# A change to a kernel

A Trainium2 kernel in raw Bass. Each change is traced through the code before it is run; then its result is given, and at the end why.

## The inputs

From the reference program:

~~~python
kernel_name = 'mk_seq_postln_d1_jaxref_r8_ede411'
_drawn_inputs = setup_inputs
def setup_inputs(seed: int=0):
    np.random.seed(seed)
    _w = jnp.asarray
    def _L0_attn_setup():
        import jax, jax.numpy as jnp
        import numpy as np
        IN_FEATURES = 256
        HEAD_NUM = 64
        D = IN_FEATURES // HEAD_NUM
        SCALE = float(np.sqrt(D))
        key = jax.random.key(seed)
        ks = jax.random.split(key, 9)
        F = IN_FEATURES
        x = jax.random.normal(ks[0], (4, 128, F), dtype=jnp.float32)
        w = lambda k: jax.random.normal(k, (F, F), dtype=jnp.float32) * 0.02
        b = lambda k: jax.random.normal(k, (F,), dtype=jnp.float32) * 0.01
        return {'x': x, 'Wq': w(ks[1]), 'bq': b(ks[2]), 'Wk': w(ks[3]), 'bk': b(ks[4]), 'Wv': w(ks[5]), 'bv': b(ks[6]), 'Wo': w(ks[7]), 'bo': b(ks[8])}
    _L0_attn_in = _L0_attn_setup()
    def _L0_ffn_setup():
        import jax, jax.numpy as jnp
        import numpy as np
        GROUP_SIZE = 64
        def ternary_quant(w_fp32, g=GROUP_SIZE):
            w = w_fp32.astype(jnp.bfloat16)
            w_g = w.reshape(-1, g)
            scale = jnp.clip(jnp.mean(jnp.abs(w_g), axis=-1, keepdims=True), 1e-08, None)
            q = jnp.clip(jnp.round(w_g / scale), -1, 1)
            w_hat = (q * scale).reshape(w.shape)
            return w + jax.lax.stop_gradient(w_hat - w)
        def rms_norm(x):
            eps = jnp.finfo(x.dtype).eps.astype(jnp.float32)
            xf = x.astype(jnp.float32)
            inv = jax.lax.rsqrt(jnp.mean(xf * xf, axis=-1, keepdims=True) + eps)
            return (xf * inv).astype(x.dtype)
        key = jax.random.key(seed)
        k1, k2, k3 = jax.random.split(key, 3)
        B, S, D = (2, 256, 256)
        H = 4 * D
        x = jax.random.normal(k1, (B, S, D), dtype=jnp.float32).astype(jnp.bfloat16)
        w_gate_up = jax.random.normal(k2, (2 * H, D), dtype=jnp.float32) * 0.02
        w_proj = jax.random.normal(k3, (D, H), dtype=jnp.float32) * 0.02
        return {'x': x, 'w_gate_up': w_gate_up, 'w_proj': w_proj}
    _L0_ffn_in = _L0_ffn_setup()
    _d = {'L0_attn_x': _L0_attn_in['x'], 'L0_attn_Wq': _L0_attn_in['Wq'], 'L0_attn_bq': _L0_attn_in['bq'], 'L0_attn_Wk': _L0_attn_in['Wk'], 'L0_attn_bk': _L0_attn_in['bk'], 'L0_attn_Wv': _L0_attn_in['Wv'], 'L0_attn_bv': _L0_attn_in['bv'], 'L0_attn_Wo': _L0_attn_in['Wo'], 'L0_attn_bo': _L0_attn_in['bo'], 'L0_ffn_w_gate_up': _L0_ffn_in['w_gate_up'], 'L0_ffn_w_proj': _L0_ffn_in['w_proj']}
    _x0 = _d['L0_attn_x']
    _d['L0_attn_x'] = jax.random.normal(jax.random.fold_in(jax.random.key(seed), 1), (4, 256, 256), dtype=_x0.dtype)
    del _x0
    return _d
def setup_inputs(seed=0):
    import zlib
    import numpy as np
    out = dict(_drawn_inputs(seed))
    spreads = {}
    factors = {'L0_attn_Wq': 8.0,
     'L0_attn_bq': 8.0,
     'L0_attn_Wk': 8.0,
     'L0_attn_bk': 64.0,
     'L0_attn_Wv': 7.458,
     'L0_attn_bv': 8.0,
     'L0_attn_Wo': 6.632,
     'L0_attn_bo': 26.852}
    for name, (base, spread) in spreads.items():
        noise = np.random.default_rng([zlib.crc32(name.encode()), seed]).standard_normal(out[name].shape)
        drawn = base * np.exp(spread * noise) if base else spread * noise
        out[name] = jnp.asarray(drawn.astype(out[name].dtype))
    for name, factor in factors.items():
        out[name] = (out[name] * factor).astype(out[name].dtype)
    return out
~~~

## The kernel

This version passes the check below.

~~~python
from contextlib import ExitStack
import numpy as np
import concourse.bass as bass
from concourse import mybir
ALU = mybir.AluOpType
ACT = mybir.ActivationFunctionType
AX_X = mybir.AxisListType.X
F32 = mybir.dt.float32
F32R = mybir.dt.float32r
BF16 = mybir.dt.bfloat16
U16 = mybir.dt.uint16
P = 128
BANK = 512
LN_EPS = 1e-5
RMS_EPS = float(np.finfo(np.float32).eps)
SCALE_FLOOR = 1e-8
GROUP = 64
SIGN_BIT, MAGNITUDE_BITS, BF16_TWO = 0x8000, 0x7FFF, 0x4000
def post_norm_layer(nc: bass.Bass, x, xT, wq, bq, wk, bk, wv, bv, wo, bo, w_gu, w_proj, out):
    B, S, F = x.shape
    ROWS = B * S
    TILES = ROWS // P
    FK = F // P
    ST = S // P
    HEADS = 4
    HD = F // HEADS
    STEPS = B * HEADS
    GU_CHUNKS = w_gu.shape[1]
    PR_CHUNKS = w_proj.shape[1] * F // BANK
    CHUNKS = GU_CHUNKS + PR_CHUNKS
    H = GU_CHUNKS * BANK // FK // 2
    UNITS = H // S
    G = B * UNITS
    WARM_UP = 7
    SCORE_SCALE = 1.0 / float(np.sqrt(HEADS))
    with ExitStack() as ctx:
        def sb(name, shape, dt):
            return ctx.enter_context(nc.sbuf_tensor(name, shape, dt))
        def sem(name):
            return ctx.enter_context(nc.semaphore(name))
        x_T = sb("x_T", [P, FK, ROWS], F32)
        x_rows = sb("x_rows", [P, TILES, F], F32)
        wq_s, wk_s, wv_s, wo_s = (sb(n, [P, FK, F], F32) for n in ("wq_s", "wk_s", "wv_s", "wo_s"))
        bq_s, bk_s = (sb(n, [P, FK], F32) for n in ("bq_s", "bk_s"))
        bq_half = sb("bq_half", [P, FK], F32)
        bv_s = sb("bv_s", [P, 2, F], F32)
        bo_s = sb("bo_s", [P, 2, F], F32)
        q_T = sb("q_T", [P, FK, ROWS], F32)
        k_T = sb("k_T", [P, FK, ROWS], F32)
        v_rows = sb("v_rows", [P, TILES, F], F32)
        probs = sb("probs", [P, 4, ST, S], F32)
        probs_T = sb("probs_T", [P, 4, ST, S], F32)
        feats_T = sb("feats_T", [P, 2, FK, S], F32)
        x1_pre = sb("x1_pre", [P, ST, F], F32)
        x1_rows = sb("x1_rows", [P, TILES, F], F32)
        x1T_hi = sb("x1T_hi", [P, FK, ROWS], F32R)
        x1T_lo = sb("x1T_lo", [P, FK, ROWS], F32R)
        neg_max = sb("neg_max", [P, STEPS, ST], F32)
        row_sum = sb("row_sum", [P, STEPS, ST], F32)
        inv_sum = sb("inv_sum", [P, STEPS, ST], F32)
        w_raw = sb("w_raw", [P, GU_CHUNKS, BANK], F32)
        w_bf = sb("w_bf", [P, CHUNKS, BANK], BF16)
        w_abs = sb("w_abs", [P, CHUNKS, BANK], BF16)
        w_half = sb("w_half", [P, CHUNKS, BANK], BF16)
        s_half = sb("s_half", [P, 2, 2, BANK], BF16)
        w_tern = sb("w_tern", [P, 4, 2, BANK], BF16)
        w_fin = sb("w_fin", [P, CHUNKS, BANK], F32R)
        table_load = sb("table_load", [P, 1], F32)
        ident = sb("ident", [P, P], F32)
        group_mean = sb("group_mean", [P, P], BF16)
        ones = sb("ones", [P, 1], F32)
        half_pow = sb("half_pow", [P, 2], F32)
        ln1_stats = sb("ln1_stats", [P, TILES, 6], F32)
        ln1_mv = sb("ln1_mv", [P, TILES, 2], F32)
        ln1_ve = sb("ln1_ve", [P, TILES], F32)
        ln1_rstd = sb("ln1_rstd", [P, TILES], F32)
        h = q_T[:, 0, :].rearrange("p (a n) -> p a n", a=2)
        h_square = w_raw[:, 0:UNITS, :]
        square_sum = w_raw[:, UNITS, :]
        square_fold = w_raw[:, UNITS + 1, 0:S]
        hT_hi = sb("hT_hi", [P, 2, BANK], F32R)
        hT_lo = sb("hT_lo", [P, 2, BANK], F32R)
        rms_ve = sb("rms_ve", [P, TILES], F32)
        rms_inv = sb("rms_inv", [P, TILES], F32)
        z = k_T[:, 0, :].rearrange("p (a t n) -> p a t n", a=2, t=ST)
        ln2_stats = sb("ln2_stats", [P, TILES, 6], F32)
        ln2_mv = sb("ln2_mv", [P, TILES, 2], F32)
        ln2_ve = sb("ln2_ve", [P, TILES], F32)
        ln2_rstd = sb("ln2_rstd", [P, TILES], F32)
        out_rows = x_rows
        bank = [ctx.enter_context(nc.psum_tensor(f"bank{i}", [P, BANK], F32)) for i in range(8)]
        proj_bank = bank[0:2]
        score_bank = bank[2:4]
        trans_bank = bank[4:6]
        feat_bank = bank[6]
        attn_bank = bank[7]
        y_bank = [bank[4:6], bank[6:8]]
        out_bank = [attn_bank] * (B - 1) + [feat_bank]
        in_xT = [sem("in_xT0"), sem("in_xT1")]
        in_xT_rest = sem("in_xT_rest")
        in_wq = [sem("in_wq0"), sem("in_wq1")]
        in_wk, in_wv, in_wo = sem("in_wk"), sem("in_wv"), sem("in_wo")
        in_bias = sem("in_bias")
        in_bv, in_bo, in_x = sem("in_bv"), sem("in_bo"), sem("in_x")
        in_w = [sem(f"in_w{i}") for i in range(3)]
        consts = sem("consts")
        table_loaded = sem("table_loaded")
        mean_ready = sem("mean_ready")
        bq_ready = sem("bq_ready")
        xbo_ready = sem("xbo_ready")
        proj_ready = sem("proj_ready")
        qk_ready = sem("qk_ready")
        v_ready = sem("v_ready")
        scores_ready = sem("scores_ready")
        max_ready = sem("max_ready")
        exp_done = sem("exp_done")
        inv_ready = sem("inv_ready")
        norm_done = sem("norm_done")
        pt_ready = sem("pt_ready")
        pt_taken = sem("pt_taken")
        pv_done = sem("pv_done")
        feats_ready = sem("feats_ready")
        attn_ready = sem("attn_ready")
        x1_pre_ready = sem("x1_pre_ready")
        ln1_seq = sem("ln1_seq")
        ln1_pow = sem("ln1_pow")
        x1_ready = sem("x1_ready")
        x1T_ready = sem("x1T_ready")
        x1T_hi_ready = sem("x1T_hi_ready")
        x1T_lo_ready = sem("x1T_lo_ready")
        wb_ready = sem("wb_ready")
        bits_ready = sem("bits_ready")
        scale_read = sem("scale_read")
        scale_ready = sem("scale_ready")
        mask_ready = sem("mask_ready")
        tern_ready = sem("tern_ready")
        ste_seq = sem("ste_seq")
        w_final = sem("w_final")
        gate_ready = sem("gate_ready")
        up_ready = sem("up_ready")
        silu_done = sem("silu_done")
        h_ready = sem("h_ready")
        hi_ready = sem("hi_ready")
        lo_ready = sem("lo_ready")
        sq_ready = sem("sq_ready")
        sum_seq = sem("sum_seq")
        ss_ready = sem("ss_ready")
        down_done = sem("down_done")
        rms_seq = sem("rms_seq")
        rms_pow = sem("rms_pow")
        z_ready = sem("z_ready")
        ln2_seq = sem("ln2_seq")
        ln2_pow = sem("ln2_pow")
        out_ready = sem("out_ready")
        stored = sem("stored")
        PAIRS = CHUNKS // 2
        plan = {-1: [("q", 0, 0), ("k", 0, 0), ("q", 0, 1)], 0: [("k", 0, 1)], 1: [("v", 0, 0)],
                4: [("v", 0, 1)], 5: [("q", 1, 0)], 6: [("k", 1, 0)], 8: [("q", 1, 1)], 9: [("k", 1, 1)],
                10: [("v", 1, 0)], 12: [("v", 1, 1)]}
        BF16_STEP = [0, 2, 4, 6, 8, 10]
        MEAN_STEP = [3, 5, 7, 9, 11, 13]
        for q, n in enumerate(MEAN_STEP):
            for u in range(2):
                plan[n + u] = plan.get(n + u, []) + [("scale", 2 * q + u, 0)]
        PV_STEP = [5, 7, 9, 11, 13, 15, 16, 17]
        FEATS_STEP = [8, 12, 16, 18]
        OUT_STEP = [9, 13, 18, 19]
        NORM1_STEP = [10, 15, 19, 20]
        X1T_STEP = [12, 17, 20, 21]
        uses, fill = [], {}
        for n in sorted(plan):
            fill[n] = range(len(uses), len(uses) + len(plan[n]))
            uses += plan[n]
        freed, counts = [], {"qk": 0, "v": 0, "scale": 0}
        for kind, _, _ in uses:
            which = "qk" if kind in "qk" else kind
            counts[which] += 1
            freed.append(({"qk": qk_ready, "v": v_ready, "scale": scale_read}[which], counts[which]))
        GU_BLOCKS = BANK // P
        def squares_read(g):
            return 4 * (g // UNITS) + max(1, g % UNITS)
        def use_of(kind, a, i):
            return uses.index((kind, a, i))
        def qk_value(kind, half, ct):
            return freed[use_of(kind, half, ct)][1]
        def sum_of_squares(b):
            return y_bank[b % 2][0][:, F:F + ST] if b < B - 1 else proj_bank[0][:, 0:ST]
        block = ctx.enter_context(nc.Block())
        @block.sync
        def _(sp):
            halfs = [slice(0, ROWS // 2), slice(ROWS // 2, ROWS)]
            for k in range(FK):
                sp.dma_start(x_T[:, k, halfs[0]], xT[:, k, halfs[0]]).then_inc(in_xT[k], 16)
            sp.dma_start(wk_s[:, :, :], wk.rearrange("(k p) n -> p k n", p=P)).then_inc(in_wk, 16)
            for i in range(2):
                sp.dma_start(bv_s[:, i, :], bv.partition_broadcast(P)).then_inc(in_bv, 16)
            sp.dma_start(w_raw[:, 0:4, :], w_gu[:, 0:4, :]).then_inc(in_w[0], 16)
            sp.dma_start(x_T[:, :, halfs[1]], xT[:, :, halfs[1]]).then_inc(in_xT_rest, 16)
            sp.dma_start(w_raw[:, 4:8, :], w_gu[:, 4:8, :]).then_inc(in_w[1], 16)
            sp.dma_start(wo_s[:, :, :], wo.rearrange("(k p) n -> p k n", p=P)).then_inc(in_wo, 16)
            sp.dma_start(x_rows[:, :, :], x.rearrange("b (t p) f -> p (b t) f", p=P)).then_inc(in_x, 16)
            for i in range(2):
                sp.dma_start(bo_s[:, i, :], bo.partition_broadcast(P)).then_inc(in_bo, 16)
            sp.wait_ge(wb_ready, 2)
            sp.dma_start(w_raw[:, 0:4, :].rearrange("p c n -> p (c n)"),
                         w_proj.rearrange("p k d -> p (k d)")).then_inc(in_w[2], 16)
            y_dram = out.rearrange("b (t p) f -> (b t) p f", p=P)
            for i in range(TILES):
                sp.wait_ge(out_ready, i + 1)
                sp.dma_start(y_dram[i], out_rows[:, i, :]).then_inc(stored, 16)
            sp.wait_ge(stored, 16 * TILES)
        @block.scalar
        def _(act):
            for k in range(FK):
                act.dma_start(wq_s[:, k, :], wq[k * P:(k + 1) * P, :]).then_inc(in_wq[k], 16)
            act.dma_start(bq_s[:, :], bq).then_inc(in_bias, 16)
            act.dma_start(bk_s[:, :], bk).then_inc(in_bias, 16)
            act.dma_start(wv_s[:, :, :], wv.rearrange("(k p) n -> p k n", p=P)).then_inc(in_wv, 16)
            def take_qk(p):
                kind, half, ct = uses[p]
                act.wait_ge(proj_ready, p + 1)
                cols = slice(half * BANK, half * BANK + BANK)
                if kind == "q":
                    act.activation(q_T[:, ct, cols], proj_bank[p % 2][:, :], ACT.Identity,
                                   bias=bq_half[:, ct:ct + 1], scale=SCORE_SCALE).then_inc(qk_ready, 1)
                else:
                    act.activation(k_T[:, ct, cols], proj_bank[p % 2][:, :], ACT.Identity,
                                   bias=bk_s[:, ct:ct + 1]).then_inc(qk_ready, 1)
            def exponentials(n):
                act.wait_ge(max_ready, n + 1)
                if n >= 4:
                    act.wait_ge(pt_ready, n - 3)
                for st in range(ST):
                    act.activation(probs[:, n % 4, st, :], score_bank[n % 2][:, st * S:(st + 1) * S],
                                   ACT.Exp, bias=neg_max[:, n, st:st + 1],
                                   accum_out=row_sum[:, n, st:st + 1]).then_inc(exp_done, 1)
            def take_pt(n):
                act.wait_ge(pt_ready, n + 1)
                if n >= 4:
                    act.wait_ge(pv_done, n // 2 - 1)
                act.copy(probs_T[:, n % 4, :, :].rearrange("p k s -> p (k s)"),
                         trans_bank[n % 2][:, :]).then_inc(pt_taken, 1)
            def take_feats(b):
                act.wait_ge(pv_done, 2 * b + 2)
                if b >= 2:
                    act.wait_ge(attn_ready, b - 1)
                act.copy(feats_T[:, b % 2, :, :].rearrange("p k s -> p (k s)"),
                         feat_bank[:, :]).then_inc(feats_ready, 1)
            def split_x1T(b):
                act.wait_ge(x1T_ready, b + 1)
                act.copy(x1T_hi[:, :, b * S:(b + 1) * S],
                         out_bank[b][:, :].rearrange("p (k s) -> p k s", k=FK)).then_inc(x1T_hi_ready, 1)
            def weights_bf16(q):
                act.wait_ge(in_w[q // 2], 16)
                c = 2 * q % GU_CHUNKS
                act.copy(w_bf[:, 2 * q:2 * q + 2, :], w_raw[:, c:c + 2, :]).then_inc(wb_ready, 1)
            def take_scale(p):
                c = uses[p][1]
                act.wait_ge(proj_ready, p + 1)
                if c >= 4:
                    act.wait_ge(tern_ready, c // 2 - 1)
                act.mul(s_half[:, c // 2 % 2, c % 2, :], proj_bank[p % 2][:, :], 0.5).then_inc(scale_read, 1)
            def silu(g):
                act.wait_ge(gate_ready, g + 1)
                if g >= 2:
                    act.wait_ge(lo_ready, g - 1)
                    act.wait_ge(sq_ready, g - 1)
                act.activation(h[:, g % 2, :], proj_bank[g % 2][:, :], ACT.Silu).then_inc(silu_done, 1)
            def round_h(g):
                act.wait_ge(h_ready, g + 1)
                if g >= 2:
                    act.wait_ge(down_done, ST * (g - 1))
                act.copy(hT_hi[:, g % 2, :], h[:, g % 2, :]).then_inc(hi_ready, 1)
            def squares(g):
                if g >= UNITS:
                    act.wait_ge(sum_seq, squares_read(g - UNITS))
                elif g == 0:
                    act.wait_ge(wb_ready, PAIRS)
                act.activation(h_square[:, g % UNITS, :], h[:, g % 2, :], ACT.Square).then_inc(sq_ready, 1)
            act.wait_ge(mean_ready, 2)
            act.activation(table_load[0:GROUP, :], group_mean[0:GROUP, 0:1], ACT.Exp).then_inc(table_loaded, 1)
            act.wait_ge(in_bias, 32)
            act.wait_ge(bq_ready, 1)
            for n in range(STEPS + G):
                g = n - STEPS
                for p in fill.get(n - 1, ()):
                    if uses[p][0] == "scale":
                        take_scale(p)
                    elif uses[p][0] in "qk":
                        take_qk(p)
                if 0 <= n - 3 < STEPS - 2:
                    take_pt(n - 3)
                if n in BF16_STEP:
                    weights_bf16(BF16_STEP.index(n))
                if n in FEATS_STEP:
                    take_feats(FEATS_STEP.index(n))
                if n - 1 in X1T_STEP and n - 1 < STEPS:
                    split_x1T(X1T_STEP.index(n - 1))
                if n < STEPS:
                    exponentials(n)
                if 0 <= g < G:
                    silu(g)
                if g == 0:
                    take_pt(STEPS - 2)
                    take_pt(STEPS - 1)
                if n in X1T_STEP and g >= 0:
                    split_x1T(X1T_STEP.index(n))
                if 0 <= g < G:
                    round_h(g)
                    squares(g)
        @block.vector
        def _(dve):
            dve.memset(group_mean[:, :], 0.0).then_inc(mean_ready, 1)
            dve.wait_ge(mean_ready, 1)
            for g in range(P // GROUP):
                part = slice(g * GROUP, (g + 1) * GROUP)
                dve.memset(group_mean[part, part], 1.0 / GROUP).then_inc(mean_ready, 1)
            dve.memset(w_tern[:, 0, 0, :], 0.0).then_inc(mean_ready, 1)
            dve.wait_ge(in_bias, 32)
            dve.tensor_scalar(bq_half[:, :], bq_s[:, :], SCORE_SCALE, None, ALU.mult).then_inc(bq_ready, 1)
            def take_v(p):
                _, half, i = uses[p]
                t = half * (TILES // 2) + 2 * i
                dve.wait_ge(proj_ready, p + 1)
                dve.wait_ge(in_bv, 32)
                dve.tensor_tensor(v_rows[:, t:t + 2, :].rearrange("p t n -> p (t n)"), proj_bank[p % 2][:, :],
                                  bv_s[:, :, :].rearrange("p t n -> p (t n)"), ALU.add).then_inc(v_ready, 1)
            def row_max(n):
                dve.wait_ge(scores_ready, n + 1)
                dve.tensor_reduce(neg_max[:, n, :], score_bank[n % 2][:, :].rearrange("p (t s) -> p t s", t=ST),
                                  AX_X, ALU.max, negate=True).then_inc(max_ready, 1)
            def normalise(n):
                dve.wait_ge(exp_done, 2 * n + 2)
                dve.reciprocal(inv_sum[:, n, :], row_sum[:, n, :]).then_inc(inv_ready, 1)
                dve.wait_ge(inv_ready, n + 1)
                for st in range(ST):
                    pr = probs[:, n % 4, st, :]
                    dve.tensor_scalar(pr, pr, inv_sum[:, n, st:st + 1], None, ALU.mult).then_inc(norm_done, 1)
            def weight_bits(q, part):
                cs = slice(2 * q, 2 * q + 2)
                wb = w_bf[:, cs, :]
                if part == 0:
                    dve.wait_ge(wb_ready, q + 1)
                    dve.tensor_scalar(w_abs[:, cs, :].bitcast(U16), wb.bitcast(U16), MAGNITUDE_BITS, None,
                                      ALU.bitwise_and).then_inc(bits_ready, 1)
                elif part == 1:
                    dve.wait_ge(bits_ready, 3 * q + 1)
                    dve.tensor_scalar(wb.bitcast(U16), wb.bitcast(U16), SIGN_BIT, BF16_TWO,
                                      ALU.bitwise_and, ALU.bitwise_or).then_inc(bits_ready, 1)
                    dve.tensor_scalar(w_half[:, cs, :], w_abs[:, cs, :], 0.5, None,
                                      ALU.mult).then_inc(bits_ready, 1)
            def ternary(q, part):
                cs = slice(2 * q, 2 * q + 2)
                sh, t = s_half[:, q % 2, :, :], w_tern[:, q % 4, :, :]
                if part == 0:
                    dve.wait_ge(scale_read, 2 * q + 2)
                    dve.tensor_scalar(sh, sh, SCALE_FLOOR_BF16 / 2, None, ALU.max).then_inc(scale_ready, 1)
                elif part == 1:
                    dve.wait_ge(scale_ready, q + 1)
                    if q >= 4:
                        dve.wait_ge(w_final, q - 3)
                    dve.tensor_tensor(t, w_abs[:, cs, :], sh, ALU.is_gt).then_inc(mask_ready, 1)
                else:
                    dve.wait_ge(mask_ready, q + 1)
                    dve.tensor_tensor(t, t, sh, ALU.mult).then_inc(tern_ready, 1)
            def norm1(b):
                ts = range(b * ST, (b + 1) * ST)
                dve.wait_ge(attn_ready, b + 1)
                dve.wait_ge(xbo_ready, b + 1)
                if b >= 1:
                    dve.wait_ge(x1_ready, ST * b)
                dve.tensor_tensor(x1_pre[:, :, :].rearrange("p t n -> p (t n)"), out_bank[b][:, :],
                                  x_rows[:, b * ST:(b + 1) * ST, :].rearrange("p t n -> p (t n)"),
                                  ALU.add).then_inc(x1_pre_ready, 1)
                dve.wait_ge(x1_pre_ready, b + 1)
                for st, t in enumerate(ts):
                    dve.bn_stats(ln1_stats[:, t, :], x1_pre[:, st, :]).then_inc(ln1_seq, 1)
                for st, t in enumerate(ts):
                    dve.wait_ge(ln1_seq, 5 * b + 1 + st)
                    dve.bn_aggr(ln1_mv[:, t, :], ln1_stats[:, t, :]).then_inc(ln1_seq, 1)
                dve.wait_ge(ln1_seq, 5 * b + 4)
                dve.tensor_scalar(ln1_ve[:, b * ST:(b + 1) * ST], ln1_mv[:, b * ST:(b + 1) * ST, 1],
                                  LN_EPS, None, ALU.add).then_inc(ln1_seq, 1)
            def norm1_apply(b):
                dve.wait_ge(ln1_pow, b + 1)
                for st in range(ST):
                    t = b * ST + st
                    dve.tensor_scalar(x1_rows[:, t, :], x1_pre[:, st, :], ln1_mv[:, t, 0:1],
                                      ln1_rstd[:, t:t + 1], ALU.subtract, ALU.mult).then_inc(x1_ready, 1)
            def split_x1T(b):
                dve.wait_ge(x1T_hi_ready, b + 1)
                dve.tensor_tensor(x1T_lo[:, :, b * S:(b + 1) * S],
                                  out_bank[b][:, :].rearrange("p (k s) -> p k s", k=FK),
                                  x1T_hi[:, :, b * S:(b + 1) * S].bitcast(F32),
                                  ALU.subtract).then_inc(x1T_lo_ready, 1)
            def gated(g):
                dve.wait_ge(silu_done, g + 1)
                dve.wait_ge(up_ready, g + 1)
                dve.tensor_tensor(h[:, g % 2, :], score_bank[g % 2][:, :], h[:, g % 2, :],
                                  ALU.mult).then_inc(h_ready, 1)
            def rest_of_h(g):
                dve.wait_ge(hi_ready, g + 1)
                if g >= 2:
                    dve.wait_ge(down_done, ST * (g - 1))
                dve.tensor_tensor(hT_lo[:, g % 2, :], h[:, g % 2, :], hT_hi[:, g % 2, :].bitcast(F32),
                                  ALU.subtract).then_inc(lo_ready, 1)
            def mean_square(b):
                dve.wait_ge(ss_ready, b + 1)
                dve.tensor_scalar(rms_ve[:, b * ST:(b + 1) * ST], sum_of_squares(b), 1.0 / H, RMS_EPS,
                                  ALU.mult, ALU.add).then_inc(rms_seq, 1)
            def add_ffn(b):
                dve.wait_ge(rms_pow, b + 1)
                if b >= 2:
                    dve.wait_ge(out_ready, ST * (b - 1))
                for st in range(ST):
                    t = b * ST + st
                    dve.wait_ge(down_done, ST * (UNITS * (b + 1) - 1) + st + 1)
                    dve.scalar_tensor_tensor(out=z[:, b % 2, st, :], in0=y_bank[b % 2][st][:, 0:F],
                                             scalar=rms_inv[:, t:t + 1], in1=x1_rows[:, t, :],
                                             op0=ALU.mult, op1=ALU.add).then_inc(z_ready, 1)
            def norm2(b):
                ts = range(b * ST, (b + 1) * ST)
                for st, t in enumerate(ts):
                    dve.wait_ge(z_ready, t + 1)
                    dve.bn_stats(ln2_stats[:, t, :], z[:, b % 2, st, :]).then_inc(ln2_seq, 1)
                for st, t in enumerate(ts):
                    dve.wait_ge(ln2_seq, 5 * b + 1 + st)
                    dve.bn_aggr(ln2_mv[:, t, :], ln2_stats[:, t, :]).then_inc(ln2_seq, 1)
                dve.wait_ge(ln2_seq, 5 * b + 4)
                dve.tensor_scalar(ln2_ve[:, b * ST:(b + 1) * ST], ln2_mv[:, b * ST:(b + 1) * ST, 1],
                                  LN_EPS, None, ALU.add).then_inc(ln2_seq, 1)
            def norm2_apply(b):
                dve.wait_ge(ln2_pow, b + 1)
                for st in range(ST):
                    t = b * ST + st
                    dve.tensor_scalar(out_rows[:, t, :], z[:, b % 2, st, :], ln2_mv[:, t, 0:1],
                                      ln2_rstd[:, t:t + 1], ALU.subtract, ALU.mult).then_inc(out_ready, 1)
            for n in range(STEPS + G + UNITS + 1):
                g = n - STEPS
                tern = [q for q in range(PAIRS) if n == MEAN_STEP[q] + 2]
                bits = [q for q in range(PAIRS) if n - 1 == BF16_STEP[q]]
                if n - 1 in X1T_STEP and n - 1 < STEPS:
                    split_x1T(X1T_STEP.index(n - 1))
                if n < STEPS:
                    row_max(n)
                if 1 <= n <= STEPS:
                    normalise(n - 1)
                if n in NORM1_STEP and g >= 0:
                    norm1(NORM1_STEP.index(n))
                if g == 0:
                    norm1_apply(1)
                if g >= UNITS + 2 and g % UNITS == 2:
                    mean_square(g // UNITS - 1)
                if g >= UNITS + 3 and g % UNITS == 3:
                    norm2(g // UNITS - 1)
                if g >= 2 * UNITS and g % UNITS == 0:
                    norm2_apply(g // UNITS - 2)
                if 0 <= g < G:
                    gated(g)
                for q in tern:
                    ternary(q, 0)
                for q in bits:
                    weight_bits(q, 0)
                for q in tern:
                    ternary(q, 1)
                for q in bits:
                    weight_bits(q, 1)
                for q in tern:
                    ternary(q, 2)
                for p in fill.get(n, ()):
                    if uses[p][0] == "v":
                        take_v(p)
                if n == X1T_STEP[0] - 1:
                    norm1_apply(0)
                if n in NORM1_STEP[0:2]:
                    norm1(NORM1_STEP.index(n))
                if n in X1T_STEP and g >= 0:
                    split_x1T(X1T_STEP.index(n))
                if n in NORM1_STEP and g >= 0:
                    norm1_apply(NORM1_STEP.index(n))
                if g >= UNITS + 2 and g % UNITS == 2:
                    add_ffn(g // UNITS - 1)
                if 0 <= g < G:
                    rest_of_h(g)
        @block.gpsimd
        def _(pool):
            pool.memset(ident[:, :], 0.0).then_inc(consts, 1)
            pool.memset(half_pow[:, :], -0.5).then_inc(consts, 1)
            pool.memset(ones[:, :], 1.0).then_inc(consts, 1)
            pool.wait_ge(consts, 3)
            pool.affine_select(out=ident[:, :], in_=ident[:, :], compare_op=ALU.not_equal, fill=1.0,
                               base=0, pattern=[[-1, P]], channel_multiplier=1).then_inc(consts, 1)
            def add_bo(b):
                xs = x_rows[:, b * ST:(b + 1) * ST, :]
                pool.tensor_tensor(xs, xs, bo_s[:, :, :], ALU.add).then_inc(xbo_ready, 1)
            def straight_through(q, part):
                cs = slice(2 * q, 2 * q + 2)
                t = w_tern[:, q % 4, :, :]
                if part == 0:
                    pool.wait_ge(tern_ready, q + 1)
                    pool.wait_ge(bits_ready, 3 * q + 3)
                    pool.tensor_tensor(t, t, w_half[:, cs, :], ALU.subtract).then_inc(ste_seq, 1)
                elif part == 1:
                    pool.wait_ge(ste_seq, 2 * q + 1)
                    pool.tensor_tensor(t, t, w_half[:, cs, :], ALU.add).then_inc(ste_seq, 1)
                else:
                    pool.wait_ge(ste_seq, 2 * q + 2)
                    pool.tensor_tensor(w_fin[:, cs, :], t, w_bf[:, cs, :], ALU.mult).then_inc(w_final, 1)
            def ln1_power(b):
                pool.wait_ge(ln1_seq, 5 * b + 5)
                pool.tensor_tensor(ln1_rstd[:, b * ST:(b + 1) * ST], ln1_ve[:, b * ST:(b + 1) * ST],
                                   half_pow[:, 0:ST], ALU.pow).then_inc(ln1_pow, 1)
            pool.wait_ge(in_x, 16)
            pool.wait_ge(in_bo, 32)
            add_bo(0)
            for q in range(PAIRS):
                straight_through(q, 0)
                straight_through(q, 1)
                if q == 2:
                    ln1_power(0)
                straight_through(q, 2)
                if q == 4:
                    ln1_power(1)
                if q + 1 < B:
                    add_bo(q + 1)
            def sum_squares(b, u):
                pool.wait_ge(sq_ready, UNITS * b + u + 1)
                if u == 1:
                    if b >= 1:
                        pool.wait_ge(sum_seq, 4 * b)
                    pool.tensor_tensor(square_sum[:, :], h_square[:, 0, :], h_square[:, 1, :],
                                       ALU.add).then_inc(sum_seq, 1)
                else:
                    pool.wait_ge(sum_seq, 4 * b + u - 1)
                    pool.tensor_tensor(square_sum[:, :], square_sum[:, :], h_square[:, u, :],
                                       ALU.add).then_inc(sum_seq, 1)
            def fold_squares(b, steps):
                pool.wait_ge(sum_seq, 4 * b + steps)
                if b >= 1:
                    pool.wait_ge(ss_ready, b)
                pool.tensor_tensor(square_fold[:, :], square_sum[:, 0:S], square_sum[:, S:2 * S],
                                   ALU.add).then_inc(sum_seq, 1)
            def rms_power(b):
                pool.wait_ge(rms_seq, b + 1)
                pool.tensor_tensor(rms_inv[:, b * ST:(b + 1) * ST], rms_ve[:, b * ST:(b + 1) * ST],
                                   half_pow[:, 0:ST], ALU.pow).then_inc(rms_pow, 1)
            def ln2_power(b):
                pool.wait_ge(ln2_seq, 5 * b + 5)
                pool.tensor_tensor(ln2_rstd[:, b * ST:(b + 1) * ST], ln2_ve[:, b * ST:(b + 1) * ST],
                                   half_pow[:, 0:ST], ALU.pow).then_inc(ln2_pow, 1)
            for b in range(B):
                if b >= 1:
                    rms_power(b - 1)
                sum_squares(b, 1)
                if b == 0:
                    ln1_power(2)
                sum_squares(b, 2)
                if b == 0:
                    ln1_power(3)
                if b >= 1:
                    ln2_power(b - 1)
                if b < B - 1:
                    sum_squares(b, 3)
                    fold_squares(b, 3)
                else:
                    fold_squares(b, 2)
            rms_power(B - 1)
            ln2_power(B - 1)
        @block.tensor
        def _(pe):
            def fill_bank(p):
                kind, a, i = uses[p]
                if p >= 2:
                    pe.wait_ge(*freed[p - 2])
                ps = proj_bank[p % 2]
                if kind == "scale":
                    pe.wait_ge(bits_ready, 3 * (a // 2) + 1)
                    last = pe.matmul(ps[:, :], group_mean[:, :], w_abs[:, a, :], start=True, stop=True)
                elif kind == "v":
                    for u in range(2):
                        t = a * (TILES // 2) + 2 * i + u
                        for k in range(FK):
                            last = pe.matmul(ps[:, u * F:(u + 1) * F], x_T[:, k, t * P:(t + 1) * P],
                                             wv_s[:, k, :], start=(k == 0), stop=(k == FK - 1))
                else:
                    w = wq_s if kind == "q" else wk_s
                    for k in range(FK):
                        if p == 0:
                            pe.wait_ge(in_xT[k], 16)
                            pe.wait_ge(in_wq[k], 16)
                        last = pe.matmul(ps[:, :], w[:, k, i * P:(i + 1) * P],
                                         x_T[:, k, a * BANK:(a + 1) * BANK], start=(k == 0), stop=(k == FK - 1))
                last.then_inc(proj_ready, 1)
            def scores(n):
                b, hd = n // HEADS, n % HEADS
                half, ct = b // 2, hd // 2
                part = slice(HD * (hd % 2), HD * (hd % 2) + HD)
                pe.wait_ge(qk_ready, qk_value("k", half, ct))
                if n >= 2:
                    pe.wait_ge(exp_done, 2 * (n - 1))
                for st in range(ST):
                    last = pe.matmul(score_bank[n % 2][:, st * S:(st + 1) * S],
                                     q_T[part, ct, b * S + st * P:b * S + (st + 1) * P],
                                     k_T[part, ct, b * S:(b + 1) * S], start=True, stop=True)
                last.then_inc(scores_ready, 1)
            def transposes(n):
                pe.wait_ge(norm_done, 2 * n + 2)
                if n >= 2:
                    pe.wait_ge(pt_taken, n - 1)
                for k in range(ST):
                    for st in range(ST):
                        last = pe.transpose(trans_bank[n % 2][:, k * S + st * P:k * S + (st + 1) * P],
                                            probs[:, n % 4, st, k * P:(k + 1) * P], ident[:, :])
                last.then_inc(pt_ready, 1)
            def weighted_values(m):
                b, ct = m // 2, m % 2
                pe.wait_ge(pt_taken, 2 * m + 2)
                pe.wait_ge(v_ready, b + 1)
                if ct == 0 and b >= 1:
                    pe.wait_ge(feats_ready, b)
                for k in range(ST):
                    for u in range(2):
                        col = (2 * ct + u) * HD
                        last = pe.matmul(feat_bank[u * HD:(u + 1) * HD, ct * S:(ct + 1) * S],
                                         v_rows[:, b * ST + k, col:col + HD], probs_T[:, (2 * m + u) % 4, k, :],
                                         start=(k == 0), stop=(k == ST - 1))
                last.then_inc(pv_done, 1)
            def attention_out(b):
                pe.wait_ge(feats_ready, b + 1)
                if b == 0:
                    pe.wait_ge(in_wo, 16)
                elif b < B - 1:
                    pe.wait_ge(x1T_lo_ready, b)
                for st in range(ST):
                    for k in range(FK):
                        last = pe.matmul(out_bank[b][:, st * F:(st + 1) * F],
                                         feats_T[:, b % 2, k, st * P:(st + 1) * P], wo_s[:, k, :],
                                         start=(k == 0), stop=(k == FK - 1))
                last.then_inc(attn_ready, 1)
            def transpose_x1(b):
                pe.wait_ge(x1_ready, ST * (b + 1))
                for k in range(FK):
                    for st in range(ST):
                        last = pe.transpose(out_bank[b][:, k * S + st * P:k * S + (st + 1) * P],
                                            x1_rows[:, b * ST + st, k * P:(k + 1) * P], ident[:, :])
                last.then_inc(x1T_ready, 1)
            def gate_up(g):
                b, u = g // UNITS, g % UNITS
                j = u * ST // GU_BLOCKS
                pe.wait_ge(x1T_lo_ready, b + 1)
                for gu, ps, ready in ((0, proj_bank[g % 2], gate_ready), (1, score_bank[g % 2], up_ready)):
                    if b == 0:
                        pe.wait_ge(w_final, 2 * j + gu + 1)
                    if g == 0 and gu == 0:
                        pe.wait_ge(scale_read, CHUNKS)
                    elif g == 0:
                        pe.wait_ge(exp_done, 2 * STEPS)
                    elif g >= 2:
                        pe.wait_ge(silu_done if gu == 0 else h_ready, g - 1)
                    for v in range(ST):
                        cols = slice((u * ST + v) % GU_BLOCKS * P, (u * ST + v) % GU_BLOCKS * P + P)
                        for k in range(FK):
                            for part in (x1T_lo, x1T_hi):
                                last = pe.matmul(ps[:, v * S:(v + 1) * S], w_fin[:, 4 * j + 2 * gu + k, cols],
                                                 part[:, k, b * S:(b + 1) * S],
                                                 start=(k == 0 and part is x1T_lo),
                                                 stop=(k == FK - 1 and part is x1T_hi))
                    last.then_inc(ready, 1)
            def down(g):
                b, u = g // UNITS, g % UNITS
                if b >= 2 and u == 0:
                    pe.wait_ge(z_ready, ST * (b - 1))
                elif g == 0:
                    pe.wait_ge(pt_taken, STEPS)
                elif g == UNITS:
                    pe.wait_ge(feats_ready, B)
                    pe.wait_ge(x1T_lo_ready, B)
                if b == 0:
                    pe.wait_ge(w_final, GU_CHUNKS // 2 + u // 2 + 1)
                pe.wait_ge(lo_ready, g + 1)
                for st in range(ST):
                    for v in range(ST):
                        for part in (hT_lo, hT_hi):
                            last = pe.matmul(y_bank[b % 2][st][:, 0:F],
                                             part[:, g % 2, v * S + st * P:v * S + (st + 1) * P],
                                             w_fin[:, GU_CHUNKS + u, v * F:(v + 1) * F],
                                             start=(u == 0 and v == 0 and part is hT_lo),
                                             stop=(u == UNITS - 1 and v == ST - 1 and part is hT_hi))
                    last.then_inc(down_done, 1)
            def row_squares(b):
                if b < B - 1:
                    pe.wait_ge(sum_seq, 4 * b + 4)
                    parts = [square_fold]
                else:
                    pe.wait_ge(sum_seq, 4 * b + 3)
                    pe.wait_ge(sq_ready, G)
                    parts = [square_fold] + [h_square[:, UNITS - 1, v * S:(v + 1) * S] for v in range(ST)]
                for st in range(ST):
                    for i, part in enumerate(parts):
                        last = pe.matmul(sum_of_squares(b)[:, st:st + 1], part[:, st * P:(st + 1) * P],
                                         ones[:, :], start=(i == 0), stop=(i == len(parts) - 1))
                last.then_inc(ss_ready, 1)
            pe.wait_ge(mean_ready, 2 + P // GROUP)
            for i in range(WARM_UP):
                pe.matmul(attn_bank[:, :], group_mean[:, :], w_tern[:, 0, 0, :], start=True, stop=True)
            for p in fill[-1]:
                if p == 1:
                    pe.wait_ge(in_wk, 16)
                fill_bank(p)
            for n in range(STEPS + G + 2):
                g = n - STEPS
                if n < STEPS:
                    scores(n)
                if 0 <= g < G:
                    gate_up(g)
                if n in PV_STEP and g < 0:
                    weighted_values(PV_STEP.index(n))
                for p in fill.get(n, ()):
                    if p == use_of("v", 0, 0):
                        pe.wait_ge(in_wv, 16)
                    if p == use_of("q", 1, 0):
                        pe.wait_ge(in_xT_rest, 16)
                    if p == use_of("scale", 0, 0):
                        pe.wait_ge(mean_ready, 1 + P // GROUP)
                    fill_bank(p)
                if n == 2:
                    pe.wait_ge(consts, 4)
                if 0 <= n - 2 < STEPS and n - 2 != STEPS - 1:
                    transposes(n - 2)
                if g == 0:
                    transposes(STEPS - 1)
                if n in PV_STEP and g >= 0:
                    weighted_values(PV_STEP.index(n))
                if n in OUT_STEP:
                    attention_out(OUT_STEP.index(n))
                if n in X1T_STEP:
                    transpose_x1(X1T_STEP.index(n))
                if g == G + 1:
                    row_squares(B - 1)
                if g >= 2:
                    down(g - 2)
                if UNITS < g < G and g % UNITS == 1:
                    row_squares(g // UNITS - 1)
def _bf16(value):
    bits = int(np.float32(value).view(np.uint32))
    bits = (bits + 0x7FFF + ((bits >> 16) & 1)) & 0xFFFF0000
    return float(np.uint32(bits).view(np.float32))
SCALE_FLOOR_BF16 = _bf16(SCALE_FLOOR)
def kernel(L0_attn_x, L0_attn_Wq, L0_attn_bq, L0_attn_Wk, L0_attn_bk, L0_attn_Wv, L0_attn_bv, L0_attn_Wo,
           L0_attn_bo, L0_ffn_w_gate_up, L0_ffn_w_proj):
    import numpy as _np
    import concourse.bacc as _bacc
    from concourse import mybir as _mybir
    from concourse.bass_utils import run_bass_kernel_spmd as _run
    x = _np.ascontiguousarray(L0_attn_x)
    B, S, F = x.shape
    xT = _np.ascontiguousarray(x.reshape(B * S, F // 128, 128).transpose(2, 1, 0))
    gu = _np.asarray(L0_ffn_w_gate_up)
    H = gu.shape[0] // 2
    gu = gu.reshape(2, H // 512, 512, F // 128, 128).transpose(4, 1, 0, 3, 2)
    gu = _np.ascontiguousarray(gu.reshape(128, -1, 512))
    pr = _np.ascontiguousarray(_np.asarray(L0_ffn_w_proj).reshape(F, H // 128, 128).transpose(2, 1, 0))
    bq, bk = (_np.asarray(a).reshape(F // 128, 128).T for a in (L0_attn_bq, L0_attn_bk))
    arrays = {"x": x, "xT": xT, "wq": L0_attn_Wq, "bq": bq, "wk": L0_attn_Wk, "bk": bk,
              "wv": L0_attn_Wv, "bv": L0_attn_bv, "wo": L0_attn_Wo, "bo": L0_attn_bo, "w_gu": gu, "w_proj": pr}
    arrays = {f"in_{n}_dram": _np.ascontiguousarray(a) for n, a in arrays.items()}
    nc = _bacc.Bacc("TRN2", target_bir_lowering=False, num_devices=1)
    args = [nc.dram_tensor(n, a.shape, _mybir.dt.from_np(a.dtype), kind="ExternalInput").ap()
            for n, a in arrays.items()]
    out = nc.dram_tensor("out_0_dram", (B, S, F), _mybir.dt.float32, kind="ExternalOutput").ap()
    post_norm_layer(nc, *args, out)
    r = _run(nc, [arrays], core_ids=[0])
    return r.results[0]["out_0_dram"]
~~~

## The check

Each version is built for the chip and then run in the instruction-level simulator with its race detector on. The run must end, and the outputs must be finite and agree with the reference within bounds. A version can fail by a data race, a semaphore race, a deadlock, NaN or inf, wrong values, a read of memory that it has not written, or a refusal by the build. The simulator fills memory that was never written with NaN and refuses most reads of bytes that still belong to an earlier tile.

## Change 1, to the kernel above

~~~diff
--- before.py
+++ after.py
@@ -165,7 +165,7 @@
         PV_STEP = [5, 7, 9, 11, 13, 15, 16, 17]
         FEATS_STEP = [8, 12, 16, 18]
         OUT_STEP = [9, 13, 18, 19]
-        NORM1_STEP = [10, 15, 19, 20]
+        NORM1_STEP = [10, 16, 19, 20]
         X1T_STEP = [12, 17, 20, 21]
         uses, fill = [], {}
         for n in sorted(plan):
@@ -294,10 +294,10 @@
                     weights_bf16(BF16_STEP.index(n))
                 if n in FEATS_STEP:
                     take_feats(FEATS_STEP.index(n))
-                if n - 1 in X1T_STEP and n - 1 < STEPS:
-                    split_x1T(X1T_STEP.index(n - 1))
                 if n < STEPS:
                     exponentials(n)
+                if n in X1T_STEP and g < 0:
+                    split_x1T(X1T_STEP.index(n))
                 if 0 <= g < G:
                     silu(g)
                 if g == 0:
@@ -439,16 +439,14 @@
                 g = n - STEPS
                 tern = [q for q in range(PAIRS) if n == MEAN_STEP[q] + 2]
                 bits = [q for q in range(PAIRS) if n - 1 == BF16_STEP[q]]
-                if n - 1 in X1T_STEP and n - 1 < STEPS:
-                    split_x1T(X1T_STEP.index(n - 1))
                 if n < STEPS:
                     row_max(n)
-                if 1 <= n <= STEPS:
+                if 1 <= n < STEPS:
                     normalise(n - 1)
+                if n == X1T_STEP[0] - 1:
+                    norm1_apply(0)
                 if n in NORM1_STEP and g >= 0:
                     norm1(NORM1_STEP.index(n))
-                if g == 0:
-                    norm1_apply(1)
                 if g >= UNITS + 2 and g % UNITS == 2:
                     mean_square(g // UNITS - 1)
                 if g >= UNITS + 3 and g % UNITS == 3:
@@ -463,6 +461,8 @@
                     weight_bits(q, 0)
                 for q in tern:
                     ternary(q, 1)
+                if n == STEPS - 1:
+                    normalise(n)
                 for q in bits:
                     weight_bits(q, 1)
                 for q in tern:
@@ -470,11 +470,9 @@
                 for p in fill.get(n, ()):
                     if uses[p][0] == "v":
                         take_v(p)
-                if n == X1T_STEP[0] - 1:
-                    norm1_apply(0)
-                if n in NORM1_STEP[0:2]:
+                if n in NORM1_STEP and g < 0:
                     norm1(NORM1_STEP.index(n))
-                if n in X1T_STEP and g >= 0:
+                if n in X1T_STEP:
                     split_x1T(X1T_STEP.index(n))
                 if n in NORM1_STEP and g >= 0:
                     norm1_apply(NORM1_STEP.index(n))
@@ -727,10 +725,10 @@
                     pe.wait_ge(consts, 4)
                 if 0 <= n - 2 < STEPS and n - 2 != STEPS - 1:
                     transposes(n - 2)
+                if n in PV_STEP and g >= 0:
+                    weighted_values(PV_STEP.index(n))
                 if g == 0:
                     transposes(STEPS - 1)
-                if n in PV_STEP and g >= 0:
-                    weighted_values(PV_STEP.index(n))
                 if n in OUT_STEP:
                     attention_out(OUT_STEP.index(n))
                 if n in X1T_STEP:
~~~

### Trace

1. The hunks, in order.
 - `NORM1_STEP[1]` goes 15 to 16: the step of `norm1(1)` and `norm1_apply(1)` (attn_bank, x1_pre, `ln1_seq`, `x1_ready`).
 - Scalar: `split_x1T(0)` moves from the front half of n=13 to n=12, after `exponentials(12)`.
 - Vector head: the early split goes, `normalise(15)` leaves n=16, `norm1_apply(0)` comes forward within n=11, and the `g == 0` `norm1_apply(1)` goes.
 - Vector middle: `normalise(15)` lands in n=15 between `ternary(5, 1)` and `ternary(5, 2)`.
 - Vector tail: early norm1 under `g < 0`; `split_x1T(0)` at the end of n=12.
 - Tensor n=16: `weighted_values(6)` before `transposes(15)`.

2. Constants: B=4, ST=FK=2, STEPS=16, UNITS=4, G=16, CHUNKS=12, PAIRS=6. Does every routine still run once? Vector norm1: n=10 gives b=0 in the tail; n=16, 19, 20 give b=1, 2, 3 at the head. Apply: b=0 at n=11, b=1, 2, 3 late in 16, 19, 20. Split on Vector: 12, 17, 20, 21. On Scalar: 12 by the `g < 0` branch, the rest by the `g >= 0` branch. `normalise`: 0..14 at n=1..15, then 15 later in n=15. Every count equals the old one, and the order within each semaphore is kept.

3. `norm1_apply(0)` earlier in n=11: can it wait on something behind it? It needs `ln1_pow` 1. Pool posts that after `straight_through(2, 1)`, which needs `tern_ready` 3 (ternary(2), n=7+2=9), `bits_ready` 9 (pair 2, n=5) and `ln1_seq` 5 (`norm1(0)`, n=10). None is behind it. Its operands x1_pre and ln1_mv were waited on by `x1_pre_ready` and `ln1_seq` 4 in `norm1(0)`, and ln1_rstd by `ln1_pow`.

4. `split_x1T(0)` at n=12: is there a cycle among Tensor, Scalar and Vector? Tensor reaches `transpose_x1(0)` in n=12 after `scores(12)` (exp_done 22, Scalar n=10), fills 20 and 21, and `transposes(10)`. The uses list puts v(1,1) at p=20 and scale 9 at p=21. Fill 20 waits for scale 7, `scale_read` 8. Fill 21 waits for scale 8, `scale_read` 9, which Scalar takes at the start of n=12 with `tern_ready` 3 from Vector n=9. `transposes(10)` needs norm_done 22 (Vector n=11) and pt_taken 9 (Scalar n=11). `transpose_x1(0)` needs `x1_ready` 2 from n=11.

5. Scalar before its split in n=12: `take_pt(9)` needs pt_ready 10 (Tensor n=11) and pv_done 3 (n=9). `take_feats(1)` needs pv_done 4 (n=11). `exponentials(12)` needs max_ready 13 (head of Vector n=12) and pt_ready 9. Vector then does `take_v(20)`, and the split waits on `x1T_hi_ready` 1. No engine waits on a later step.

6. attn_bank over those steps: Scalar reads it first, and Vector only after `x1T_hi_ready`, so the readers do not meet. The next writer is `attention_out(1)` at Tensor n=13, gated by `pe.wait_ge(x1T_lo_ready, b)` with b=1. The Trainium skill's PSUM page makes any pair of engines on a bank and quadrant an error; this chain keeps them apart.

7. `normalise(15)` in n=15: does exp_done 32 arrive? Scalar n=15 takes scale 11 (`tern_ready` 4, ternary(3) at n=11), `take_pt(12)` (pt_ready 13 from Tensor n=14; pv_done 5 from n=13), then `exponentials(15)` with max_ready 16 from the head of Vector n=15 and pt_ready 12 from Tensor n=13. Tensor `scores(15)` needs exp_done 28. All of this lies before the new wait. `inv_ready` 16 orders reciprocal before multiply. Between `mask_ready` and the final ternary multiply, the buffers are disjoint, and `dve.wait_ge(mask_ready, q + 1)` still guards w_tern.

8. `norm1(1)` at n=16: it waits attn_ready 2 (Tensor n=13), xbo_ready 2 and x1_ready 2 (n=11), which protects x1_pre. Pool stops at `ln1_power(1)` after pair 4, now until Vector n=16. Who needs w_final 6 before then? ternary(5) waits w_final 2; `gate_up(0)` needs 1 and 2; gate_up(2) needs at most 4; down(0) needs 5, posted before the power. The value 6 is needed by down(2) only, at n=20. Pool is therefore never needed while it is stopped.

9. `norm1_apply(1)` now sits after `gated(0)`. `gated(0)` needs silu_done 1 and up_ready 1. `gate_up(0)` opens Tensor n=16 with x1T_lo_ready 1, w_final 1 and 2, scale_read 12, exp_done 32: all posted by n=15 work. Scalar reaches `silu(0)` after `take_pt(13)` (Tensor n=15) and `take_feats(2)` (pv_done 6, Tensor n=15). So `gated(0)` completes without `norm1_apply(1)`. The apply needs ln1_pow 2, from ln1_seq 10, already posted. `rest_of_h(0)` needs hi_ready 1.

10. Tensor n=16 swap: is hi_ready held back? After `transposes(14)` (norm_done 30, pt_taken 13 from Scalar n=15), `weighted_values(6)` waits pt_taken 14, v_ready 4 and feats_ready 3. Scalar posts the 14 and the 3 before `silu(0)`, so nothing waits on transposes(15). Then `transposes(15)` needs norm_done 32, given in Vector n=15, and pt_taken 14. Scalar's `take_pt(14)` and `take_pt(15)` wait pt_ready 15, 16 and pv_done 6, then `round_h(0)`. probs_T slots: values(6) reads 0 and 1; the two copies write 2 and 3, last read by values(5), which is pv_done 6. feat_bank is free through feats_ready 3.

11. n=17: Tensor runs `gate_up(1)`, `weighted_values(7)` (pt_taken 16), and `transpose_x1(1)` with x1_ready 4 from the end of Vector n=16. That wait also puts the overwrite of attn_bank after Vector's read in `norm1(1)`. Scalar splits after `silu(1)`, Vector after `gated(1)`. `attention_out(2)` at n=18 waits x1T_lo_ready 2. `down(0)` has pt_taken 16 and lo_ready 1. `norm1(2)` at n=19 waits x1_ready 4 before rewriting x1_pre. From here the stream matches the old one.

12. Operands and shapes are unchanged, and so is the arithmetic of each value; no new buffer exists. The riskiest new access is the earlier pair of reads of attn_bank in n=12, closed by `x1T_hi_ready` and by `pe.wait_ge(x1T_lo_ready, b)`. The riskiest new wait is exp_done 32 inside Vector n=15, which Scalar reaches from work already issued. No fault was found, so a pass is forecast.

Verdict before the run: it passes the check (chance of passing: 95 in 100).

### Result

The version passed the check.

## Why change 1 passed

A near version deadlocked:

~~~text
DeadlockException: Deadlock detected!
simulate(): machine quiescent with 24 timeline(s) still parked — deadlock:
  Core 0: ACT waits for PE, PE waits for ACT.
  Core 0: ACT is stuck at I-264 (EventSemaphore, just before kernel.py:241): pt_ready (Sem128) is 15 and must be >= 16. PE I-1318 (Matmult, kernel.py:610) would add 1, but comes 8 instructions after I-1309, where PE is stuck.
  Core 0: PE is stuck at I-1309 (Matmult, kernel.py:622): feats_ready (Sem131) is 2 and must be >= 3. ACT I-272 (TensorCopy, kernel.py:247) would add 1, but comes 5 instructions after I-264, where ACT is stuck; 1 more instruction would add to it.
[cut]
~~~

From that version to this one:

~~~diff
--- before.py
+++ after.py
@@ -164,5 +164,5 @@
                 plan[n + u] = plan.get(n + u, []) + [("scale", 2 * q + u, 0)]
         PV_STEP = [5, 7, 9, 11, 13, 15, 16, 17]
-        FEATS_STEP = [8, 12, 17, 18]
+        FEATS_STEP = [8, 12, 16, 18]
         OUT_STEP = [9, 13, 18, 19]
         NORM1_STEP = [10, 16, 19, 20]
~~~

Change 1's tensor hunk puts `weighted_values(6)` before `transposes(15)` at n=16, so the tensor engine must receive `feats_ready` 3 before it can post `pt_ready` 16. The code rule is that the two engines may not each wait for an increment queued behind the other's current wait.

With `FEATS_STEP = [8, 12, 16, 18]`, Scalar runs `take_feats(2)` at n=16 ahead of `silu(0)`, `take_pt(14)` and `take_pt(15)`. It needs `pv_done` 6, from `weighted_values(5)` at tensor n=15, and `attn_ready` 1. Value 3 therefore arrives, `weighted_values(6)` issues, `transposes(15)` follows and `take_pt(15)` is released.

The near version's 17 puts `take_feats(2)` one Scalar step later, behind `take_pt(15)`. Its message shows that ring: ACT I-264 holds at `pt_ready` 15 of 16, PE I-1309 at `feats_ready` 2 of 3, each missing increment behind the other's wait (8 and 5 instructions). The one further adder is likely `take_feats(3)`.

In the kernel before change 1, `transposes(15)` stood first, so `pt_ready` 16 did not depend on `feats_ready` 3. That order with 17 is not run.

The moved `attn_bank` reads at n=12 stay ordered by `x1T_hi_ready` and by `pe.wait_ge(x1T_lo_ready, b)` in `attention_out(1)`.

On a chip. No chip run of this version is shown, and a pass in the simulator leaves that open.

The trace in hindsight. Step 10 decided it: it lists `pt_taken` 14, `v_ready` 4 and `feats_ready` 3 for `weighted_values(6)` and notes that Scalar posts the 14 and the 3 before `silu(0)`, hence before `take_pt(15)`. The near run stops on exactly that pair when the 3 comes later. Recounted and holding: fills 20 and 21 with `scale_read` 8 and 9, `norm_done` 22, `pv_done` 6 for both last copies, and `w_final` 5 for `down(0)` and 6 for `down(2)` at n=20. One statement in step 8 is false: value 6 of `w_final` is not needed by `down(2)` only, since `down(3)` (u = 3) waits for it too, at n=21. That is later than `down(2)`, so the step's conclusion about Pool stands. The result settles the deadlock doubts of steps 3 to 5 and 7 to 11 for the simulator; no step rested on left-out lines.

To carry over. When a change swaps two waiting blocks on one engine, list the increments that the block now first needs and check that the peer engine posts each of them before any wait of its own on the block now second.
